# A change to a kernel

A Trainium2 kernel in raw Bass. Each change is traced through the code before it is run; then its result is given, and at the end why.

## The inputs

From the reference program:

~~~python
kernel_name = 'mk_conv_preact_d4_conv_nchw8_r2_9cd7cc'
~~~

The reference program's inputs, by name, type and shape:

~~~text
x: float32 [16, 8, 256, 256]
L1_conv_ln_gamma: float32 [128]
L1_conv_ln_beta: float32 [128]
L1_conv_in_proj_w: float32 [512, 128]
L1_conv_conv_w: float32 [256, 1, 4]
L1_conv_conv_b: float32 [256]
L1_conv_x_proj_w: float32 [72, 256]
L1_conv_dt_proj_w: float32 [256, 8]
L1_conv_dt_proj_b: float32 [256]
L1_conv_A_log: float32 [256, 32]
L1_conv_D: float32 [256]
L1_conv_out_proj_w: float32 [128, 256]
L2_conv_weight: float32 [8, 8, 3, 3]
L2_conv_bias: float32 [8]
L3_conv_weight: float32 [8, 8, 3, 3]
L3_conv_bias: float32 [8]
~~~

## The kernel

This version passes the check below. Parts that the changes do not touch are left out, as marked.

~~~python
from contextlib import ExitStack
import concourse.bass as bass
from concourse import mybir
F32 = mybir.dt.float32
BF16 = mybir.dt.bfloat16
ALU = mybir.AluOpType
ACT = mybir.ActivationFunctionType
P = 128
B, C, H, W = 16, 8, 256, 256
R = 4
TH, TW = H // R, W // R
L = TH * TW
BAND = H // (P // C)
NB = H // BAND
BANDS = BAND // R
T = 512
NC = L // T
TROWS = T // TW
CB = T // W
DI = 256
NH = DI // P
S = 32
DTR = 8
TAPS = 4
PAD = TAPS - 1
XR = 2 * S + DTR
ER = 2 * 3 * C
BORDER = -2.0
EPS = 1e-5
RING = 2
# ... lines 31 to 82 stand in the diff
    with ExitStack() as ctx:
        def sb(name, shape, dt=F32):
            return ctx.enter_context(nc.sbuf_tensor(name, shape, dt))
        def ps(name, shape):
            return ctx.enter_context(nc.psum_tensor(name, shape, F32))
        def sem(name):
            return ctx.enter_context(nc.semaphore(name))
        center_m = sb("center_m", [P, P])
        mean_m = sb("mean_m", [P, P])
        ident = sb("ident", [P, P])
        group_m = sb("group_m", [P, P])
        group_z = sb("group_z", [P, P])
        halo_keep = sb("halo_keep", [P, 4])
        select = sb("select", [3 * S, S * P], BF16)
        w_x = sb("w_x", [P, TAPS, DI])
        w_z = sb("w_z", [P, DI])
        w_xp = sb("w_xp", [P, NH, XR])
        w_dt = sb("w_dt", [2 * S + DTR, DI])
        w_out = sb("w_out", [P, NH, P])
        conv_bias = sb("conv_bias", [P, NH])
        dt_bias = sb("dt_bias", [P, NH])
# ... lines 104 to 107 left out
        w_main = [sb(f"w_main{n}", [P, 3, P]) for n in range(2)]
        w_edge = [sb(f"w_edge{n}", [ER + 1, P]) for n in range(2)]
        eps_col = sb("eps_col", [P, 1])
# ... lines 111 to 113 left out
        x1 = sb("x1", [P, L])
        z = sb("z", [P, L])
        padded = sb("padded", [P, NB + 2, W + 2])
        edge = sb("edge", [2 * S, 2, T])
        stats = sb("stats", [P, 4, NC, 6])
        mv = sb("mv", [P, 4, 2])
        g_mean = sb("g_mean", [P, 4])
        g_dev = sb("g_dev", [P, 4])
        g_var = sb("g_var", [P, 4])
        g_log = sb("g_log", [P, 4])
# ... lines 124 to 127 left out
        g1 = sb("g1", [P, T])
        x2 = sb("x2", [P, 2, T])
        u_ln = sb("u_ln", [P, PAD + T])
        cen = sb("cen", [P, T])
        sq = sb("sq", [P, T])
        rstd = sb("rstd", [P, T])
        xz = sb("xz", [P, 2, NH, T])
        xc = sb("xc", [P, 2, NH, T])
        zs = sb("zs", [P, 2, NH, T])
        dt = sb("dt", [P, 2, NH, T])
        dtx = sb("dtx", [P, 2, NH, T])
        rest = sq[0:2 * S, :]
        parts = sb("parts", [2 * S, 3, T], BF16)
        dt_rows = cen
        b_parts = sb("b_parts", [3 * S, 2, T], BF16)
        c_parts = sb("c_parts", [3 * S, 2, T], BF16)
# ... lines 144 to 155 stand in the diff
        select_in = sem("select_in")
# ... lines 157 to 164 stand in the diff
        x1_in = sem("x1_patch_in")
        st = sem("group_stats")
        gs = sem("group_norm_steps")
        ga = sem("group_rstd")
        g1_done = sem("g1_done")
        base_done = sem("x1_plus_g1")
        x2_out = sem("x2_chunk_out")
# ... lines 172 to 179 left out
        silu_done = sem("silu_done")
        hi_done = sem("part_hi")
# ... lines 182 to 188 left out
        b_cast = sem("b_broadcast")
        c_cast = sem("c_broadcast")
        u_made = sem("state_input")
        a_made = sem("decay")
        c_copied = sem("c_copied")
        h_done = sem("h_done")
        kept = sem("carry_kept")
        hc_done = sem("hc_done")
        summed = sem("y_summed")
        skip_done = sem("y_plus_skip")
# ... lines 199 to 209 stand in the diff
            if name in ("raw_first", "x1_first"):
                return ("raw_first", "x1_first").index(name)
            if name in ("z0_last", "z1_last"):
                return 2 + 3 * B + ("z0_last", "z1_last").index(name)
            return b * 3 + 2 + ("joint", "z1", "x1").index(name)
# ... lines 215 to 224 stand in the diff
            at = c * S + s - n
# ... lines 226 to 232 stand in the diff
        def _(sp):
            def load(dst, src):
                sp.dma_start(dst, src).then_inc(weights_in, 16)
# ... lines 236 to 274 left out
            def load_x1(number):
                sp.wait_ge(x1_rows_out, number * (BANDS * 16) + BANDS * 16)
# ... lines 277 to 279 left out
            def move_parts(b, c):
                sp.wait_ge(lo_done, chunk(b, c + 1))
# ... lines 282 to 295 stand in the diff
            def z_source(k):
                return x2_dram.rearrange("t p w -> t (p w)").rearrange("(g l) (m v) -> l m g v", l=BANDS, v=W)[k]
            def load_edge(b, n, k, conv="conv"):
# ... lines 299 to 312 stand in the diff
                        sp.dma_start(out_rows(image, k * R + r), rows).then_inc(stored, 16)
            def out_rows(image, r):
                return out[bass.ds(image, 1)].rearrange("o c (g r) w -> r (o c) g w", r=BAND)[r]
            sp.wait_ge(setup_p, SETUP_P)
            sp.wait_ge(setup_v, SETUP_V)
# ... lines 318 to 325 left out
            sp.sem_inc(stored, BAND * 16)
            with sp.Fori(0, B) as b:
                image_ahead, image_behind = sp.snap((b + 1) % B), sp.snap((b + (B - 1)) % B)
                for c in range(NC):
                    for s in range(S):
# ... lines 331 to 340 stand in the diff
                        if (c, s) == X1_LOAD:
                            sp.wait_ge(base_done, chunk(b, NC - 1))
                            load_x1(b + 1)
                        for n in range(2):
                            if (c, s) == PADDED_AT[n]:
# ... lines 346 to 357 stand in the diff
                    load_edge(B, n, k, "conv_last")
            store_output(B, B - 1, "conv_last")
            sp.wait_ge(stored, (B + 2) * BAND * 16)
        @block.gpsimd
        def _(pool):
            pool.memset(w_edge[0][:, :], 0.0).then_inc(edge_zero, 1)
            pool.memset(w_edge[1][:, :], 0.0).then_inc(edge_zero, 1)
            pool.memset(raw[:, :, :], 0.0).then_inc(setup_p, 1)
# ... lines 366 to 377 stand in the diff
            pool.tensor_tensor(x2[:, 0], x1[:, 0:T], g1[:, :], ALU.add).then_inc(base_done, 1)
            scale_tokens(0, -1)
# ... lines 380 to 394 left out
        def _(act):
            act.preload_act_table_set(LOG_EXP)
            act.wait_ge(weights_in, N_WEIGHTS * 16)
            act.activation(a_neg[:, :], a_neg[:, :], ACT.Exp).then_inc(setup_a, 1)
            act.wait_ge(select_in, 16)
            act.activation(select[:, :], x1[0:3 * S, :], ACT.Copy).then_inc(setup_a, 1)
# ... lines 401 to 418 stand in the diff
                    act.activation(u_ln[:, 0:PAD], u_ln[:, T:T + PAD], ACT.Copy).then_inc(carry_u, 1)
                else:
                    act.memzero(u_ln[:, 0:PAD]).then_inc(carry_u, 1)
                act.wait_ge(carry_u, chunk(b, c + 1))
                act.wait_ge(scaled, chunk(b, c + 1))
# ... lines 424 to 454 stand in the diff
            def keep(b, c, s):
                act.wait_ge(h_done, state(b, c, s, NH))
                act.activation(carry[:, :, s:s + 1], h[:, s % RING, :, T - 1:T], ACT.Copy).then_inc(kept, 1)
# ... lines 458 to 474 left out
            with act.Fori(0, B) as b:
                for c in range(NC):
                    act.wait_ge(dt_done, chunk(b, c))
# ... lines 478 to 490 stand in the diff
                            centered(b, c)
                        if s == VAR + 1:
                            token_rstd(b, c)
# ... lines 494 to 512 stand in the diff
                                group_rstd(b, name)
            group_rstd(B, "z0_last")
            group_rstd(B, "z1_last")
        @block.tensor
        def _(pe):
            pe.wait_ge(weights_in, N_WEIGHTS * 16)
            pe.wait_ge(setup_v, SETUP_V)
# ... lines 520 to 532 stand in the diff
                group_product(b, name, lambda n: mv[:, n, 0:1])
            def group_var(b, name):
                pe.wait_ge(gs, norm_number(b, name) * GS + 4)
                take_scratch(b, "gn_var", name)
                group_product(b, name, lambda n: g_var[:, n:n + 1])
# ... lines 538 to 611 stand in the diff
                for c in range(NC):
                    pe.wait_ge(parts_in, chunk(b, c, 6 * 16))
                    for s in range(S):
# ... lines 615 to 635 stand in the diff
            def own(ins):
                nonlocal steps
# ... lines 638 to 668 left out
            def group_local(b, name):
                lo, hi = NORMS[name]
                dve.wait_ge(st, norm_number(b, name) + 1)
                dve.memset(spare[:, :], 0.0)
                for n in range(lo, hi):
                    last = dve.bn_aggr(mv[:, n, :], stats[:, n, :, :])
                last.then_inc(gs, 1)
# ... lines 676 to 684 stand in the diff
                dve.wait_ge(gs, at + 3)
                dve.tensor_tensor(g_var[:, lo:hi], g_dev[:, lo:hi], mv[:, lo:hi, 1], ALU.add).then_inc(gs, 1)
            def group_shift(b, name):
                lo, hi = NORMS[name]
# ... lines 689 to 708 left out
            def dilate(number, k, step):
# ... lines 710 to 731 left out
                elif step == 5 + has_halo:
                    ins = dve.tensor_tensor(vmax[:, :, 0:W].rearrange("p r (q w) -> p r q w", q=R),
                                            top.rearrange("p r (w q) -> p r q w", q=R),
                                            raw[:, k * R + 1:(k + 1) * R + 1, :].rearrange("p r (w q) -> p r q w", q=R),
                                            ALU.add)
                else:
                    return
# ... lines 739 to 745 stand in the diff
                normed(Z0 + n, padded[:, 1:NB + 1, 1:W + 1].rearrange("p g (w q) -> p g q w", q=R),
# ... lines 747 to 759 stand in the diff
            def make_u(b, c, s):
                if s == 0:
                    dve.wait_ge(dtx_done, chunk(b, c))
                dve.wait_ge(b_cast, state(b, c, s))
                dve.wait_ge(h_done, state(b, *behind(c, s, RING), NH))
                dve.tensor_tensor(u_in[:, s % RING], dtx[:, c % 2],
                                  b_ps[:, s % 2:s % 2 + 1, :].broadcast_to([P, NH, T]), ALU.mult).then_inc(u_made, 1)
            def scan(b, c, s):
                r = s % RING
                dve.wait_ge(hc_done, state(b, *behind(c, s, RING)))
                if (c or s >= RING) and (c < NC - 1 or s < RING):
                    dve.wait_ge(kept, kept_state(b, *behind(c, s, RING)))
                dve.wait_ge(u_made, state(b, c, s))
# ... lines 773 to 783 stand in the diff
            def softplus_sum(b, c):
                dve.wait_ge(ln_done, chunk(b, c + 1))
                dve.tensor_tensor(dt[:, (c + 1) % 2], xz[:, 0], xz[:, 1], ALU.add).then_inc(dt_done, 1)
            def dt_times_x(b, c):
                dve.wait_ge(dt_done, chunk(b, c + 1))
# ... lines 789 to 811 stand in the diff
            halo_scales(0)
            for k in range(BANDS):
                for step in range(len(DIL_SLOTS)):
                    dilate(0, k, step)
            dve.wait_ge(x1_in, C * 16)
            for k in range(NC):
                last = x1_stats(k)
# ... lines 819 to 830 left out
            with dve.Fori(0, B) as b:
                make_u(b, 0, 0)
                for c in range(NC):
                    for s in range(S):
# ... lines 835 to 851 stand in the diff
                                dve.wait_ge(raw_in, (b + 2) * 3 * 16)
                            raw_stats(s - RAW_STATS[1])
                        if c == Z_STATS[0] and 0 <= s - Z_STATS[1] < NC:
                            if s == Z_STATS[1]:
                                dve.wait_ge(z_in, (b + 1) * BANDS * 16)
                            last = z_stats(Z0, s - Z_STATS[1])
# ... lines 858 to 860 left out
                        if c == X1_STATS[0] and 0 <= s - X1_STATS[1] < NC:
                            if s == X1_STATS[1]:
                                dve.wait_ge(x1_in, (b + 2) * C * 16)
                            last = x1_stats(s - X1_STATS[1])
# ... lines 865 to 874 left out
                        for n in range(2):
                            if PADDED_AT[n] == (c, s):
# ... lines 877 to 891 stand in the diff
            last.then_inc(st, 1)
            for n, name in enumerate(("z0_last", "z1_last")):
                group_local(B, name)
# ... lines 895 to 899 left out
def tables():
# ... lines 901 to 903 left out
    group_z = (in_comb[:, None] == in_comb[None, :]) / 32
# ... lines 905 to 933 left out
    for n, (w, bias) in enumerate(((L2_conv_weight, L2_conv_bias), (L3_conv_weight, L3_conv_bias))):
# ... lines 935 to 953 left out
~~~

## The check

Each version is built for the chip and then run in the instruction-level simulator with its race detector on. The run must end, and the outputs must be finite and agree with the reference within bounds. A version can fail by a data race, a semaphore race, a deadlock, NaN or inf, wrong values, a read of memory that it has not written, or a refusal by the build. The simulator fills memory that was never written with NaN and refuses most reads of bytes that still belong to an earlier tile.

## Change 1, to the kernel above

~~~diff
--- before.py
+++ after.py
@@ -31,52 +31,57 @@
 LAG = 3
 GS = 5
 LOG_EXP = "natural_log_exp_and_others"
-CENTER, VAR, OUT, XPROJ = 0, 2, 4, 19
-X_AT, Z_AT, DT_AT = (6, 9), (12, 14), (22, 24)
-BLOCKS = (16, 26, 29)
+CENTER, VAR, OUT = 0, 2, 4
+X_AT, Z_AT = ((5, 6, 7, 8), (10, 11, 12, 13)), ((15,), (17,))
+XPROJ, DT_AT = (20, 21), ((24,), (26,))
+SKIP, GATE, RESIDUAL, STORE_X2, BASE = OUT - 2, OUT - 1, OUT + 1, OUT + 2, OUT + 5
+SILU = Z_AT[-1][-1] + 2
+SOFTPLUS = DT_AT[-1][-1] + 2
+MOVE_PARTS = XPROJ[-1] + 5
+PLACES = ((14, 16, 18, 19), (22, 23, 25, 27), (29, 31, S + 2, S + 2))
 CONV_AT = {}
 for n, places in enumerate((((1, 0), (1, 1), (1, 2), (2, 0), (2, 1), (2, 2), (3, 0), (3, 1)),
-                            ((4, 1), (4, 2), (5, 0), (5, 1), (5, 2), (6, 0), (7, 0), (7, 1)))):
+                            ((4, 0), (4, 1), (4, 2), (5, 0), (5, 1), (5, 2), (6, 0), (7, 0)))):
     for k, (c, place) in enumerate(places):
-        CONV_AT[n, k] = (c, BLOCKS[place])
-MEAN_AT = {"joint": (0, 26), "z1": (3, 29), "x1": (6, 26)}
-VAR_AT = {"joint": (0, 28), "z1": (4, 16), "x1": (6, 28)}
-DIL_SLOTS = (1, 4, 8, 12, 15, 19, 22)
-PADDED_AT = ((0, 31), (4, 19))
-RAW_STATS, Z_STATS, X1_STATS = (0, 6), (0, 18), (6, 18)
-BASE, X1_LOAD = 8, (6, 9)
+        CONV_AT[n, k] = [c * S + s for s in PLACES[place]]
+MEAN_AT = {"joint": (0, 22), "z1": (3, 30), "x1": (6, 24)}
+VAR_AT = {"joint": (0, 24), "z1": (4, 2), "x1": (6, 26)}
+DIL_SLOTS = (6, 8, 10, 12, 15, 17, 19)
+PADDED_AT = ((0, 27), (4, 5))
+LOAD_Z = (0, STORE_X2 + 1)
+RAW_STATS, Z_STATS, X1_STATS = (0, 6), (0, 14), (6, 16)
+X1_LOAD = (6, BASE + 1)
 RAW, Z0, Z1, X1 = range(4)
 NORMS = {"raw_first": (RAW, RAW + 1), "x1_first": (X1, X1 + 1), "joint": (RAW, Z0 + 1), "z1": (Z1, Z1 + 1),
          "x1": (X1, X1 + 1), "z0_last": (Z0, Z0 + 1), "z1_last": (Z1, Z1 + 1)}
 def tensor_extras(c, s):
-    work = []
-    for name, at in (("center", CENTER), ("var", VAR), ("xproj", XPROJ)):
-        if s == at:
-            work.append((1, (name, c)))
-    if s == OUT and c > 0:
-        work.append((1, ("out", c - 1)))
+    at_state = {("center", c): [CENTER], ("var", c): [VAR], ("out", c): [OUT, OUT], ("xproj", c): XPROJ}
     for half in range(NH):
-        if s in (X_AT[half], X_AT[half] + 1):
-            work.append((s - X_AT[half], ("x", c, half)))
-        if s == Z_AT[half]:
-            work.append((1, ("z", c, half)))
-        if s == DT_AT[half]:
-            work.append((1, ("dt", c, half)))
-    for (n, k), (at_c, at_s) in CONV_AT.items():
-        if at_c == c and s in (at_s, at_s + 1):
-            work.append((s - at_s, ("conv", n, k)))
+        at_state["x", c, half] = X_AT[half]
+        at_state["z", c, half] = Z_AT[half]
+        at_state["dt", c, half] = DT_AT[half]
+    work = [(part, use) for use, states in at_state.items() for part, at in enumerate(states) if at == s]
+    for (n, k), states in CONV_AT.items():
+        work += [(part, ("conv", n, k)) for part, at in enumerate(states) if at == c * S + s]
     for name in MEAN_AT:
         if MEAN_AT[name] == (c, s):
-            work.append((1, ("gn_mean", name)))
+            work.append((0, ("gn_mean", name)))
         if VAR_AT[name] == (c, s):
-            work.append((1, ("gn_var", name)))
+            work.append((0, ("gn_var", name)))
     return work
+def n_parts(use):
+    return {"x": TAPS, "conv": 4, "conv_last": 4, "out": NH, "out_last": NH, "xproj": NH}.get(use[0], 1)
+def bank_of(use):
+    return 0 if use[0] in ("center", "var", "x", "z", "xproj", "dt") else 1
 FIRST_USES = [("gn_mean", "raw_first"), ("gn_var", "raw_first"), ("gn_mean", "x1_first"), ("gn_var", "x1_first"),
               ("center", -1), ("var", -1), ("x", -1, 0), ("x", -1, 1), ("z", -1, 0), ("z", -1, 1), ("xproj", -1),
               ("dt", -1, 0), ("dt", -1, 1)]
-USES = [use for c in range(NC) for s in range(S) for part, use in tensor_extras(c, s) if part] + [("out", NC - 1)]
-LAST_USES = ([("gn_mean", "z0_last"), ("gn_var", "z0_last")] + [("conv_last", 0, k) for k in range(NC)]
+BODY_USES = [use for c in range(NC) for s in range(S) for part, use in tensor_extras(c, s)
+             if part == n_parts(use) - 1]
+LAST_USES = ([("out_last", 0), ("gn_mean", "z0_last"), ("gn_var", "z0_last")] + [("conv_last", 0, k) for k in range(NC)]
              + [("gn_mean", "z1_last"), ("gn_var", "z1_last")] + [("conv_last", 1, k) for k in range(NC)])
+BY_BANK = [[[use for use in uses if bank_of(use) == bank] for uses in (FIRST_USES, BODY_USES, LAST_USES)]
+           for bank in range(2)]
 def build(nc, x, scan_w, conv_w, const, out):
     x1_dram = nc.dram_tensor("x1_dram", (C, TH, R, R, TW), F32, kind="Internal").ap()
     x2_dram = nc.dram_tensor("x2_dram", (TH, P, TW), F32, kind="Internal").ap()
@@ -144,12 +149,13 @@
         u_in = sb("u_in", [P, RING, NH, T])
         h = sb("h", [P, RING, NH, T])
         hc = sb("hc", [P, RING, NH, T])
+        a = sb("a", [P, RING, NH, T])
         c_sb = sb("c_sb", [P, RING, T])
         carry = sb("carry", [P, NH, S])
-        scratch = ps("scratch", [P, T])
+        proj_ps = ps("proj_ps", [P, T])
+        side_ps = ps("side_ps", [P, T])
         b_ps = ps("b_ps", [P, 2, T])
-        c_ps = ps("c_ps", [P, T])
-        a_ps = ps("a_ps", [P, NH, T])
+        c_ps = ps("c_ps", [P, 2, T])
         y_ps = ps("y_ps", [P, NH, T])
         weights_in = sem("weights_in")
         edge_zero = sem("edge_weights_zero")
@@ -157,8 +163,10 @@
         setup_v = sem("setup_v")
         setup_a = sem("setup_a")
         setup_p = sem("setup_p")
-        filled = sem("scratch_filled")
-        emptied = sem("scratch_emptied")
+        proj_filled = sem("proj_ps_filled")
+        proj_emptied = sem("proj_ps_emptied")
+        side_filled = sem("side_ps_filled")
+        side_emptied = sem("side_ps_emptied")
         raw_in = sem("raw_in")
         dil = sem("dilation_steps")
         x1_rows_out = sem("x1_rows_out")
@@ -199,11 +207,12 @@
         gated = sem("y_gated")
         block = ctx.enter_context(nc.Block())
         def used(b, *use):
-            if use in FIRST_USES:
-                return FIRST_USES.index(use) + 1
-            if use in LAST_USES:
-                return len(FIRST_USES) + B * len(USES) + LAST_USES.index(use) + 1
-            return b * len(USES) + len(FIRST_USES) + USES.index(use) + 1
+            first, body, last = BY_BANK[bank_of(use)]
+            if use in first:
+                return first.index(use) + 1
+            if use in last:
+                return len(first) + B * len(body) + last.index(use) + 1
+            return b * len(body) + len(first) + body.index(use) + 1
         def read(b, *use):
             return used(b, *use) + 1
         def norm_number(b, name):
@@ -215,10 +224,10 @@
         def chunk(b, c, n=1):
             return (b * NC + (c + 1)) * n
         def state(b, c, s, n=1):
-            return (b * (NC * S) + (c * S + s + 1 + RING)) * n
+            return (b * (NC * S) + (c * S + s + 1 + LAG)) * n
         def start_ahead(engine, *semaphores, n=1):
             for semaphore in semaphores:
-                engine.sem_inc(semaphore, RING * n)
+                engine.sem_inc(semaphore, LAG * n)
         def kept_state(b, c, s):
             return b * ((NC - 1) * S) + (c * S + s + 1)
         def behind(c, s, n):
@@ -226,7 +235,7 @@
             return at // S, at % S
         N_WEIGHTS = 33
         SETUP_V = 4 + TAPS + 2 * (9 + 6)
-        SETUP_P = 4
+        SETUP_P = 8
         DIL_AT = [4 + 6 * (k + 1) + 1 + (k == BANDS - 1) for k in range(BANDS)]
         DIL = DIL_AT[-1]
         @block.sync
@@ -282,14 +291,16 @@
                 for k in range(3):
                     for rows, to in ((slice(0, S), b_parts), (slice(S, 2 * S), c_parts)):
                         sp.dma_start(to[k * S:(k + 1) * S, (c + 1) % 2, :], parts[rows, k, :]).then_inc(parts_in, 16)
-            def store_x2(b, c):
-                sp.wait_ge(emptied, read(b, "out", c))
-                if c == 0:
+            def store_x2(b, use):
+                c = use[1]
+                sp.wait_ge(side_emptied, read(b, *use))
+                if c == 1:
                     sp.wait_ge(z_in, b * (BANDS * 16) + BANDS * 16)
-                sp.dma_start(x2_dram[c * TROWS:(c + 1) * TROWS].rearrange("t p w -> p t w"),
-                             x2[:, c % 2].rearrange("p (t w) -> p t w", w=TW)).then_inc(x2_out, 16)
+                at = (c - 1) % NC
+                sp.dma_start(x2_dram[at * TROWS:(at + 1) * TROWS].rearrange("t p w -> p t w"),
+                             x2[:, (c + 1) % 2].rearrange("p (t w) -> p t w", w=TW)).then_inc(x2_out, 16)
             def load_z(b):
-                sp.wait_ge(x2_out, b * (NC * 16) + 16)
+                sp.wait_ge(x2_out, chunk(b, 0, 16) + 16)
                 for k in range(BANDS):
                     sp.dma_start(z[k * C * R:(k + 1) * C * R, :].rearrange("p (g w) -> p g w", g=NB),
                                  z_source(k)).then_inc(z_in, 16)
@@ -299,14 +310,14 @@
                 if k < 2:
                     sp.wait_ge(padded_done, b * 2 + n + 1)
                 else:
-                    sp.wait_ge(filled, used(b, conv, n, k - 2))
+                    sp.wait_ge(side_filled, used(b, conv, n, k - 2))
                 for dw in range(3):
                     sp.dma_start(edge[dw * C:(dw + 1) * C, k % 2, :].rearrange("p (g w) -> p g w", w=W),
                                  padded[P - C * R + R - 1:P:R, CB * k:CB * (k + 1), dw:dw + W]).then_inc(edge_in[k % 2], 16)
                     sp.dma_start(edge[(3 + dw) * C:(4 + dw) * C, k % 2, :].rearrange("p (g w) -> p g w", w=W),
                                  padded[0:C * R:R, CB * k + 2:CB * (k + 1) + 2, dw:dw + W]).then_inc(edge_in[k % 2], 16)
             def store_output(b, image, conv="conv"):
-                sp.wait_ge(emptied, read(b, conv, 1, NC - 1))
+                sp.wait_ge(side_emptied, read(b, conv, 1, NC - 1))
                 for k in range(BANDS):
                     for r in range(R):
                         rows = raw[k * C * R + r:(k + 1) * C * R:R, 1:BAND + 1, :]
@@ -331,10 +342,11 @@
                         if (c, s) == (0, 0):
                             sp.wait_ge(stored, b * (BAND * 16) + BAND * 16)
                             load_raw(image_ahead)
+                        if s == STORE_X2:
+                            store_x2(b, ("out", c))
+                        if (c, s) == LOAD_Z:
                             load_z(b)
-                        if s == OUT + 2 and c > 0:
-                            store_x2(b, c - 1)
-                        if s == 24:
+                        if s == MOVE_PARTS:
                             move_parts(b, c)
                         if s == DIL_SLOTS[-1] and 1 <= c <= BANDS:
                             store_x1_rows(b + 1, c - 1)
@@ -346,12 +358,12 @@
                                 load_edge(b, n, 0)
                                 load_edge(b, n, 1)
                             for k in range(2, NC):
-                                if CONV_AT[n, k - 2] == (c, s - 1):
+                                if CONV_AT[n, k - 2][-1] + 1 == c * S + s:
                                     load_edge(b, n, k)
-                        if CONV_AT[1, NC - 1] == (c, s - 2):
+                        if CONV_AT[1, NC - 1][-1] + 2 == c * S + s:
                             store_output(b, image_behind)
-                store_x2(b, NC - 1)
             sp.wait_ge(stored, (B + 1) * BAND * 16)
+            store_x2(B, ("out_last", 0))
             load_z(B)
             for n in range(2):
                 for k in range(NC):
@@ -366,12 +378,14 @@
             pool.memset(padded[:, :, :], 0.0).then_inc(setup_p, 1)
             pool.memset(edge[:, :, :], 1.0).then_inc(setup_p, 1)
             pool.memset(z[:, :], 0.0).then_inc(setup_p, 1)
+            for nothing in (xc[:, 1], zs[:, 1], x2[:, 1, :], hc[:, :, :, :]):
+                pool.memset(nothing, 0.0).then_inc(setup_p, 1)
             def scale_tokens(b, c):
                 pool.wait_ge(rstd_done, chunk(b, c + 1))
                 pool.tensor_tensor(cen[:, :], cen[:, :], rstd[:, :], ALU.mult).then_inc(scaled, 1)
             def make_base(b, c):
                 pool.wait_ge(g1_done, chunk(b, c + 1))
-                pool.wait_ge(x2_out, chunk(b, c, 16))
+                pool.wait_ge(x2_out, chunk(b, c, 16) + 16)
                 at = (c + 1) % NC
                 pool.tensor_tensor(x2[:, at % 2], x1[:, at * T:(at + 1) * T], g1[:, :], ALU.add).then_inc(base_done, 1)
             pool.wait_ge(g1_done, 1)
@@ -401,18 +415,18 @@
             act.wait_ge(setup_v, 1)
             def group_rstd(b, name):
                 lo, hi = NORMS[name]
-                act.wait_ge(filled, used(b, "gn_var", name))
-                act.activation(g_log[:, lo:hi], scratch[:, 0:hi - lo], ACT.Ln, bias=eps_col[:, :]).then_inc(emptied, 1)
-                act.wait_ge(emptied, read(b, "gn_var", name))
+                act.wait_ge(side_filled, used(b, "gn_var", name))
+                act.activation(g_log[:, lo:hi], side_ps[:, 0:hi - lo], ACT.Ln, bias=eps_col[:, :]).then_inc(side_emptied, 1)
+                act.wait_ge(side_emptied, read(b, "gn_var", name))
                 act.activation(g_rstd[:, lo:hi], g_log[:, lo:hi], ACT.Exp, scale=-0.5).then_inc(ga, 1)
             def centered(b, c):
-                act.wait_ge(filled, used(b, "center", c))
-                act.activation(cen[:, :], scratch[:, :], ACT.Copy)
-                act.activation(sq[:, :], scratch[:, :], ACT.Square).then_inc(emptied, 1)
+                act.wait_ge(proj_filled, used(b, "center", c))
+                act.activation(cen[:, :], proj_ps[:, :], ACT.Copy)
+                act.activation(sq[:, :], proj_ps[:, :], ACT.Square).then_inc(proj_emptied, 1)
             def token_rstd(b, c):
-                act.wait_ge(filled, used(b, "var", c))
-                act.activation(rstd[:, :], scratch[:, :], ACT.Ln, bias=eps_col[:, :]).then_inc(emptied, 1)
-                act.wait_ge(emptied, read(b, "var", c))
+                act.wait_ge(proj_filled, used(b, "var", c))
+                act.activation(rstd[:, :], proj_ps[:, :], ACT.Ln, bias=eps_col[:, :]).then_inc(proj_emptied, 1)
+                act.wait_ge(proj_emptied, read(b, "var", c))
                 act.activation(rstd[:, :], rstd[:, :], ACT.Exp, scale=-0.5).then_inc(rstd_done, 1)
             def layer_norm(b, c):
                 if (c + 1) % NC:
@@ -424,31 +438,31 @@
                 act.activation(u_ln[:, PAD:], cen[:, :], ACT.Identity, bias=beta[:, :],
                                scale=gamma[:, :]).then_inc(u_done, 1)
             def copy_x(b, c, half):
-                act.wait_ge(filled, used(b, "x", c, half))
-                act.activation(xz[:, 0, half], scratch[:, :], ACT.Identity,
-                               bias=conv_bias[:, half:half + 1]).then_inc(emptied, 1)
+                act.wait_ge(proj_filled, used(b, "x", c, half))
+                act.activation(xz[:, 0, half], proj_ps[:, :], ACT.Identity,
+                               bias=conv_bias[:, half:half + 1]).then_inc(proj_emptied, 1)
             def copy_z(b, c, half):
-                act.wait_ge(filled, used(b, "z", c, half))
-                act.activation(xz[:, 1, half], scratch[:, :], ACT.Copy).then_inc(emptied, 1)
+                act.wait_ge(proj_filled, used(b, "z", c, half))
+                act.activation(xz[:, 1, half], proj_ps[:, :], ACT.Copy).then_inc(proj_emptied, 1)
             def silus(b, c):
-                act.wait_ge(emptied, read(b, "z", c, NH - 1))
+                act.wait_ge(proj_emptied, read(b, "z", c, NH - 1))
                 act.activation(xc[:, (c + 1) % 2], xz[:, 0], ACT.Silu)
                 act.activation(zs[:, (c + 1) % 2], xz[:, 1], ACT.Silu).then_inc(silu_done, 1)
                 act.preload_act_table_set(LOG_EXP)
             def split_hi(b, c):
-                act.wait_ge(filled, used(b, "xproj", c))
-                act.activation(dt_rows[2 * S:XR, :], scratch[2 * S:XR, :], ACT.Copy)
-                act.activation(parts[:, 0, :], scratch[0:2 * S, :], ACT.Copy).then_inc(hi_done, 1)
+                act.wait_ge(proj_filled, used(b, "xproj", c))
+                act.activation(dt_rows[2 * S:XR, :], proj_ps[2 * S:XR, :], ACT.Copy)
+                act.activation(parts[:, 0, :], proj_ps[0:2 * S, :], ACT.Copy).then_inc(hi_done, 1)
             def split_mid(b, c):
-                act.wait_ge(emptied, read(b, "xproj", c))
+                act.wait_ge(proj_emptied, read(b, "xproj", c))
                 act.activation(parts[:, 1, :], rest[:, :], ACT.Copy).then_inc(mid_done, 1)
             def softplus_in(b, c, half):
-                act.wait_ge(filled, used(b, "dt", c, half))
-                act.activation(xz[:, 0, half], scratch[:, :], ACT.Abs, bias=dt_bias[:, half:half + 1])
-                act.activation(xz[:, 1, half], scratch[:, :], ACT.Relu,
-                               bias=dt_bias[:, half:half + 1]).then_inc(emptied, 1)
+                act.wait_ge(proj_filled, used(b, "dt", c, half))
+                act.activation(xz[:, 0, half], proj_ps[:, :], ACT.Abs, bias=dt_bias[:, half:half + 1])
+                act.activation(xz[:, 1, half], proj_ps[:, :], ACT.Relu,
+                               bias=dt_bias[:, half:half + 1]).then_inc(proj_emptied, 1)
             def softplus_log(b, c):
-                act.wait_ge(emptied, read(b, "dt", c, NH - 1))
+                act.wait_ge(proj_emptied, read(b, "dt", c, NH - 1))
                 act.activation(xz[:, 0], xz[:, 0], ACT.Exp, scale=-1.0).then_inc(exp_done, 1)
                 act.wait_ge(exp_done, chunk(b, c + 1))
                 act.activation(xz[:, 0], xz[:, 0], ACT.Ln, bias=1.0).then_inc(ln_done, 1)
@@ -478,13 +492,13 @@
                     for s in range(S):
                         r = s % RING
                         for half in range(NH):
-                            act.wait_ge(h_done, state(b, *behind(c, s, 1), NH) - (NH - 1 - half))
+                            act.wait_ge(h_done, state(b, *behind(c, s, RING), NH) - (NH - 1 - half))
                             at = half * S + s
-                            act.activation(a_ps[:, half], dt[:, c % 2, half], ACT.Exp,
+                            act.activation(a[:, r, half], dt[:, c % 2, half], ACT.Exp,
                                            scale=a_neg[:, at:at + 1]).then_inc(a_made, 1)
                         act.wait_ge(c_cast, state(b, c, s))
                         act.wait_ge(hc_done, state(b, *behind(c, s, RING)))
-                        act.activation(c_sb[:, r], c_ps[:, :], ACT.Copy).then_inc(c_copied, 1)
+                        act.activation(c_sb[:, r], c_ps[:, s % 2], ACT.Copy).then_inc(c_copied, 1)
                         if (c or s) and (c < NC - 1 or s == 0):
                             keep(b, *behind(c, s, 1))
                         if s == CENTER + 1:
@@ -494,19 +508,19 @@
                         if s == VAR + 2:
                             layer_norm(b, c)
                         for half in range(NH):
-                            if s == X_AT[half] + 2:
+                            if s == X_AT[half][-1] + 1:
                                 copy_x(b, c, half)
-                            if s == Z_AT[half] + 1:
+                            if s == Z_AT[half][-1] + 1:
                                 copy_z(b, c, half)
-                            if s == DT_AT[half] + 1:
+                            if s == DT_AT[half][-1] + 1:
                                 softplus_in(b, c, half)
-                        if s == Z_AT[-1] + 1:
+                        if s == SILU:
                             silus(b, c)
-                        if s == XPROJ + 1:
+                        if s == XPROJ[-1] + 1:
                             split_hi(b, c)
-                        if s == XPROJ + 3:
+                        if s == XPROJ[-1] + 3:
                             split_mid(b, c)
-                        if s == DT_AT[-1] + 1:
+                        if s == SOFTPLUS:
                             softplus_log(b, c)
                         for name in VAR_AT:
                             if VAR_AT[name] == (c, s - 1):
@@ -520,13 +534,13 @@
             pe.wait_ge(setup_a, 2)
             pe.wait_ge(setup_p, SETUP_P)
             def take_scratch(b, *use):
-                pe.wait_ge(emptied, used(b, *use))
+                pe.wait_ge(proj_emptied if bank_of(use) == 0 else side_emptied, used(b, *use))
             def group_product(b, name, rhs):
                 lo, hi = NORMS[name]
                 for n in range(lo, hi):
-                    mm = pe.matmul(scratch[:, n - lo:n - lo + 1], (group_z if n in (Z0, Z1) else group_m)[:, :],
+                    mm = pe.matmul(side_ps[:, n - lo:n - lo + 1], (group_z if n in (Z0, Z1) else group_m)[:, :],
                                    rhs(n), start=True, stop=True, skip_group_check=True)
-                mm.then_inc(filled, 1)
+                mm.then_inc(side_filled, 1)
             def group_mean(b, name):
                 pe.wait_ge(gs, norm_number(b, name) * GS + 1)
                 take_scratch(b, "gn_mean", name)
@@ -538,74 +552,83 @@
             def center(b, c):
                 pe.wait_ge(g1_done, chunk(b, c + 1))
                 take_scratch(b, "center", c)
-                pe.matmul(scratch[:, :], center_m[:, :], g1[:, :], start=True, stop=True).then_inc(filled, 1)
+                pe.matmul(proj_ps[:, :], center_m[:, :], g1[:, :], start=True, stop=True).then_inc(proj_filled, 1)
             def variance(b, c):
                 take_scratch(b, "var", c)
-                pe.matmul(scratch[:, :], mean_m[:, :], sq[:, :], start=True, stop=True).then_inc(filled, 1)
-            def project_x(b, c, half, part):
-                if part == 0:
+                pe.matmul(proj_ps[:, :], mean_m[:, :], sq[:, :], start=True, stop=True).then_inc(proj_filled, 1)
+            def project_x(b, c, half, tap):
+                if tap == 0:
                     pe.wait_ge(u_done, chunk(b, c + 1))
                     take_scratch(b, "x", c, half)
-                for k in range(part * TAPS // 2, (part + 1) * TAPS // 2):
-                    mm = pe.matmul(scratch[:, :], w_x[:, k, half * P:(half + 1) * P], u_ln[:, k:k + T],
-                                   start=(k == 0), stop=(k == TAPS - 1), skip_group_check=True)
-                if part:
-                    mm.then_inc(filled, 1)
+                mm = pe.matmul(proj_ps[:, :], w_x[:, tap, half * P:(half + 1) * P], u_ln[:, tap:tap + T],
+                               start=(tap == 0), stop=(tap == TAPS - 1), skip_group_check=True)
+                if tap == TAPS - 1:
+                    mm.then_inc(proj_filled, 1)
             def project_z(b, c, half):
                 take_scratch(b, "z", c, half)
-                pe.matmul(scratch[:, :], w_z[:, half * P:(half + 1) * P], u_ln[:, PAD:],
-                          start=True, stop=True).then_inc(filled, 1)
-            def x_proj(b, c):
-                pe.wait_ge(silu_done, chunk(b, c + 1))
-                take_scratch(b, "xproj", c)
-                for half in range(NH):
-                    mm = pe.matmul(scratch[0:XR, :], w_xp[:, half, :], xc[:, (c + 1) % 2, half],
-                                   start=(half == 0), stop=(half == NH - 1))
-                mm.then_inc(filled, 1)
+                pe.matmul(proj_ps[:, :], w_z[:, half * P:(half + 1) * P], u_ln[:, PAD:],
+                          start=True, stop=True).then_inc(proj_filled, 1)
+            def x_proj(b, c, half):
+                if half == 0:
+                    pe.wait_ge(silu_done, chunk(b, c + 1))
+                    take_scratch(b, "xproj", c)
+                mm = pe.matmul(proj_ps[0:XR, :], w_xp[:, half, :], xc[:, (c + 1) % 2, half],
+                               start=(half == 0), stop=(half == NH - 1), skip_group_check=True)
+                if half == NH - 1:
+                    mm.then_inc(proj_filled, 1)
             def dt_proj(b, c, half):
                 pe.wait_ge(hi_done, chunk(b, c + 1))
                 take_scratch(b, "dt", c, half)
-                pe.matmul(scratch[:, :], w_dt[2 * S:XR, half * P:(half + 1) * P], dt_rows[2 * S:XR, :],
-                          start=True, stop=True).then_inc(filled, 1)
-            def out_proj(b, c):
-                pe.wait_ge(gated, chunk(b, c))
-                take_scratch(b, "out", c)
-                for half in range(NH):
-                    mm = pe.matmul(scratch[:, :], w_out[:, half, :], xc[:, c % 2, half],
-                                   start=(half == 0), stop=(half == NH - 1))
-                mm.then_inc(filled, 1)
+                pe.matmul(proj_ps[:, :], w_dt[2 * S:XR, half * P:(half + 1) * P], dt_rows[2 * S:XR, :],
+                          start=True, stop=True).then_inc(proj_filled, 1)
+            def out_proj(b, use, half):
+                c = use[1]
+                if half == 0:
+                    pe.wait_ge(gated, chunk(b, c))
+                    take_scratch(b, *use)
+                mm = pe.matmul(side_ps[:, :], w_out[:, half, :], xc[:, (c + 1) % 2, half],
+                               start=(half == 0), stop=(half == NH - 1), skip_group_check=True)
+                if half == NH - 1:
+                    mm.then_inc(side_filled, 1)
             def sum_states(b, c, s):
                 pe.wait_ge(hc_done, state(b, c, s))
-                if s == 0 and c:
-                    pe.wait_ge(skip_done, chunk(b, c - 1, NH))
                 for half in range(NH):
+                    if s == 0:
+                        pe.wait_ge(skip_done, chunk(b, c, NH) - (NH - 1 - half))
                     mm = pe.matmul(y_ps[:, half], ident[:, :], hc[:, s % RING, half],
                                    start=(s == 0), stop=(s == S - 1), skip_group_check=True)
                 mm.then_inc(summed, 1)
             def convolve(b, use, part):
                 _, n, k = use
-                out_rows = scratch[:, :].rearrange("p (g w) -> p g w", w=W)
                 if part == 0:
                     pe.wait_ge(padded_done, b * 2 + n + 1)
                     take_scratch(b, *use)
-                for dw in ((0, 1), (2,))[part]:
-                    pe.matmul(out_rows, w_main[n][:, dw, :], padded[:, 1 + CB * k:1 + CB * (k + 1), dw:dw + W],
-                              start=(dw == 0), stop=False, skip_group_check=True)
-                if part:
+                if part < 3:
+                    pe.matmul(side_ps[:, :].rearrange("p (g w) -> p g w", w=W), w_main[n][:, part, :],
+                              padded[:, 1 + CB * k:1 + CB * (k + 1), part:part + W],
+                              start=(part == 0), stop=False, skip_group_check=True)
+                else:
                     pe.wait_ge(edge_in[k % 2], b * (NC * 6 * 16) + ((n * NC + k) // 2 + 1) * (6 * 16))
-                    pe.matmul(scratch[:, :], w_edge[n][:, :], edge[0:ER + 1, k % 2, :],
-                              start=False, stop=True, skip_group_check=True).then_inc(filled, 1)
+                    pe.matmul(side_ps[:, :], w_edge[n][:, :], edge[0:ER + 1, k % 2, :],
+                              start=False, stop=True, skip_group_check=True).then_inc(side_filled, 1)
             def extra(b, part, use):
                 name, *at = use
-                if name == "conv":
+                if name in ("conv", "conv_last"):
                     convolve(b, use, part)
+                elif name in ("out", "out_last"):
+                    out_proj(b, use, part)
                 elif name == "x":
                     project_x(b, *at, part)
+                elif name == "xproj":
+                    x_proj(b, *at, part)
                 else:
-                    {"center": center, "var": variance, "z": project_z, "xproj": x_proj, "dt": dt_proj,
-                     "out": out_proj, "gn_mean": group_mean, "gn_var": group_var}[name](b, *at)
+                    {"center": center, "var": variance, "z": project_z, "dt": dt_proj,
+                     "gn_mean": group_mean, "gn_var": group_var}[name](b, *at)
+            for half in range(NH):
+                mm = pe.matmul(y_ps[:, half], ident[:, :], hc[:, 0, half], start=True, stop=False,
+                               skip_group_check=True)
             for use in FIRST_USES:
-                for part in ((0, 1) if use[0] == "x" else (1,)):
+                for part in range(n_parts(use)):
                     extra(0, part, use)
             start_ahead(pe, b_cast, c_cast, summed)
             with pe.Fori(0, B) as b:
@@ -615,21 +638,16 @@
                         sel = select[:, s * P:(s + 1) * P]
                         pe.wait_ge(u_made, state(b, *behind(c, s, 2)))
                         pe.matmul(b_ps[:, s % 2], sel, b_parts[:, c % 2, :], start=True, stop=True).then_inc(b_cast, 1)
-                        pe.wait_ge(c_copied, state(b, *behind(c, s, 1)))
-                        pe.matmul(c_ps[:, :], sel, c_parts[:, c % 2, :], start=True, stop=True).then_inc(c_cast, 1)
-                        if c or s >= LAG:
-                            sum_states(b, *behind(c, s, LAG))
+                        pe.wait_ge(c_copied, state(b, *behind(c, s, 2)))
+                        pe.matmul(c_ps[:, s % 2], sel, c_parts[:, c % 2, :], start=True, stop=True).then_inc(c_cast, 1)
+                        sum_states(b, *behind(c, s, LAG))
                         for part, use in tensor_extras(c, s):
                             extra(b, part, use)
-                for s in range(S - LAG, S):
-                    sum_states(b, NC - 1, s)
-                out_proj(b, NC - 1)
+            for s in range(LAG):
+                sum_states(B, *behind(0, s, LAG))
             for use in LAST_USES:
-                if use[0] == "conv_last":
-                    convolve(B, use, 0)
-                    convolve(B, use, 1)
-                else:
-                    extra(B, 1, use)
+                for part in range(n_parts(use)):
+                    extra(B, part, use)
         @block.vector
         def _(dve):
             steps = 0
@@ -676,9 +694,9 @@
             def group_deviation(b, name):
                 lo, hi = NORMS[name]
                 at = norm_number(b, name) * GS
-                dve.wait_ge(filled, used(b, "gn_mean", name))
-                dve.tensor_copy(g_mean[:, lo:hi], scratch[:, 0:hi - lo]).then_inc(emptied, 1)
-                dve.wait_ge(emptied, read(b, "gn_mean", name))
+                dve.wait_ge(side_filled, used(b, "gn_mean", name))
+                dve.tensor_copy(g_mean[:, lo:hi], side_ps[:, 0:hi - lo]).then_inc(side_emptied, 1)
+                dve.wait_ge(side_emptied, read(b, "gn_mean", name))
                 dve.tensor_tensor(g_dev[:, lo:hi], mv[:, lo:hi, 0], g_mean[:, lo:hi], ALU.subtract).then_inc(gs, 1)
                 dve.wait_ge(gs, at + 2)
                 dve.tensor_tensor(g_dev[:, lo:hi], g_dev[:, lo:hi], g_dev[:, lo:hi], ALU.mult).then_inc(gs, 1)
@@ -739,7 +757,7 @@
                 dilation_step(number, at, ins)
             def make_g1(b, c):
                 at = (c + 2) % NC
-                dve.wait_ge(filled, used(b, "center", c))
+                dve.wait_ge(proj_filled, used(b, "center", c))
                 dve.wait_ge(base_done, chunk(b, c + 1))
                 normed(X1, g1[:, :], x1[:, at * T:(at + 1) * T]).then_inc(g1_done, 1)
             def pad(b, n):
@@ -747,13 +765,13 @@
                        z[:, :].rearrange("p (g q w) -> p g q w", g=NB, q=R)).then_inc(padded_done, 1)
             def add_conv(b, use):
                 _, n, k = use
-                dve.wait_ge(filled, used(b, *use))
+                dve.wait_ge(side_filled, used(b, *use))
                 block_z = z[:, k * T:(k + 1) * T].rearrange("p (g q w) -> p g q w", g=CB, q=R)
                 block_o = raw[:, 1 + CB * k:1 + CB * (k + 1), :].rearrange("p g (w q) -> p g q w", q=R)
-                dve.tensor_tensor(block_o if n else block_z, scratch[:, :].rearrange("p (g w q) -> p g q w", g=CB, q=R),
-                                  block_z, ALU.add).then_inc(emptied, 1)
+                dve.tensor_tensor(block_o if n else block_z, side_ps[:, :].rearrange("p (g w q) -> p g q w", g=CB, q=R),
+                                  block_z, ALU.add).then_inc(side_emptied, 1)
                 if n == 0:
-                    dve.wait_ge(emptied, read(b, *use))
+                    dve.wait_ge(side_emptied, read(b, *use))
                     last = z_stats(Z1, k)
                     if k == NC - 1:
                         last.then_inc(st, 1)
@@ -773,11 +791,11 @@
                 for half in range(NH):
                     dve.wait_ge(a_made, state(b, c, s, NH) - (NH - 1 - half))
                     start = carry[:, half, s:s + 1] if c else 0.0
-                    dve.tensor_tensor_scan(h[:, r, half], a_ps[:, half], u_in[:, r, half], start,
+                    dve.tensor_tensor_scan(h[:, r, half], a[:, r, half], u_in[:, r, half], start,
                                            ALU.mult, ALU.add).then_inc(h_done, 1)
             def split_rest(b, c):
                 dve.wait_ge(hi_done, chunk(b, c + 1))
-                dve.tensor_tensor(rest[:, :], scratch[0:2 * S, :], parts[:, 0, :], ALU.subtract).then_inc(emptied, 1)
+                dve.tensor_tensor(rest[:, :], proj_ps[0:2 * S, :], parts[:, 0, :], ALU.subtract).then_inc(proj_emptied, 1)
             def split_lo(b, c):
                 dve.wait_ge(mid_done, chunk(b, c + 1))
                 dve.tensor_tensor(parts[:, 2, :], rest[:, :], parts[:, 1, :], ALU.subtract).then_inc(lo_done, 1)
@@ -789,23 +807,27 @@
                 dve.wait_ge(silu_done, chunk(b, c + 1))
                 at = (c + 1) % 2
                 dve.tensor_tensor(dtx[:, at], dt[:, at], xc[:, at], ALU.mult).then_inc(dtx_done, 1)
-            def gate(b, c):
-                dve.wait_ge(summed, state(b, c, S - 1))
+            def add_skip(b, c):
                 for half in range(NH):
-                    dve.scalar_tensor_tensor(out=xc[:, c % 2, half], in0=xc[:, c % 2, half],
+                    dve.wait_ge(summed, state(b, *behind(c, 0, 1)))
+                    dve.scalar_tensor_tensor(out=xc[:, (c + 1) % 2, half], in0=xc[:, (c + 1) % 2, half],
                                              scalar=d_skip[:, half:half + 1], in1=y_ps[:, half],
                                              op0=ALU.mult, op1=ALU.add).then_inc(skip_done, 1)
+            def gate(b, c):
                 dve.wait_ge(skip_done, chunk(b, c, NH))
-                dve.tensor_tensor(xc[:, c % 2], xc[:, c % 2], zs[:, c % 2], ALU.mult).then_inc(gated, 1)
-            def residual(b, c):
-                dve.wait_ge(filled, used(b, "out", c))
-                dve.wait_ge(base_done, chunk(b, c))
-                dve.tensor_tensor(x2[:, c % 2], x2[:, c % 2], scratch[:, :], ALU.add).then_inc(emptied, 1)
+                dve.tensor_tensor(xc[:, (c + 1) % 2], xc[:, (c + 1) % 2], zs[:, (c + 1) % 2],
+                                  ALU.mult).then_inc(gated, 1)
+            def residual(b, use):
+                c = use[1]
+                dve.wait_ge(side_filled, used(b, *use))
+                dve.tensor_tensor(x2[:, (c + 1) % 2], x2[:, (c + 1) % 2], side_ps[:, :],
+                                  ALU.add).then_inc(side_emptied, 1)
             dve.wait_ge(raw_in, 3 * 16)
             for k in range(NC):
                 last = raw_stats(k)
             last.then_inc(st, 1)
-            dve.sem_inc(emptied, 1)
+            dve.sem_inc(proj_emptied, 1)
+            dve.sem_inc(side_emptied, 1)
             group_local(0, "raw_first")
             group_deviation(0, "raw_first")
             group_shift(0, "raw_first")
@@ -835,17 +857,19 @@
                         if s + 1 < S or c + 1 < NC:
                             make_u(b, *behind(c, s, -1))
                         scan(b, c, s)
-                        if s == OUT - 2 and c > 0:
-                            gate(b, c - 1)
-                        if s == OUT + 1 and c > 0:
-                            residual(b, c - 1)
-                        if s == XPROJ + 2:
+                        if s == SKIP:
+                            add_skip(b, c)
+                        if s == GATE:
+                            gate(b, c)
+                        if s == RESIDUAL:
+                            residual(b, ("out", c))
+                        if s == XPROJ[-1] + 2:
                             split_rest(b, c)
-                        if s == XPROJ + 4:
+                        if s == XPROJ[-1] + 4:
                             split_lo(b, c)
-                        if s == DT_AT[-1] + 2:
+                        if s == SOFTPLUS + 1:
                             softplus_sum(b, c)
-                        if s == DT_AT[-1] + 3:
+                        if s == SOFTPLUS + 2:
                             dt_times_x(b, c)
                         if c == RAW_STATS[0] and 0 <= s - RAW_STATS[1] < NC:
                             if s == RAW_STATS[1]:
@@ -877,15 +901,16 @@
                                 pad(b, n)
                         if 1 <= c <= BANDS and s in DIL_SLOTS:
                             dilate(b + 1, c - 1, DIL_SLOTS.index(s))
-                        for (n, k), (at_c, at_s) in CONV_AT.items():
-                            if (at_c, at_s + 2) == (c, s):
+                        for (n, k), states in CONV_AT.items():
+                            if states[-1] + 1 == c * S + s:
                                 add_conv(b, ("conv", n, k))
                                 if (n, k) == (0, NC - 1):
                                     group_local(b, "z1")
                         if s == S - 1:
                             make_g1(b, c)
-                gate(b, NC - 1)
-                residual(b, NC - 1)
+            add_skip(B, 0)
+            gate(B, 0)
+            residual(B, ("out_last", 0))
             dve.wait_ge(z_in, (B + 1) * BANDS * 16)
             for k in range(NC):
                 last = z_stats(Z0, k)
~~~

### Trace

1. Hunks in order.
 - Constants: slots are re-timed, and `CONV_AT` becomes lists of flat state numbers.
 - Uses: split over `proj_ps` and `side_ps`, with `n_parts`, `bank_of`, `BY_BANK`.
 - Buffers: `a` [P,2,2,512] fp32 in SBUF, `c_ps` with two banks, `a_ps` and `scratch` gone.
 - Semaphores: `filled`/`emptied` become two pairs.
 - Numbering: `used` counts per bank; `state` and `start_ahead` use LAG=3 instead of RING=2; `SETUP_P` is 8.
 - Sync: `store_x2` now runs every chunk at s=6 and `load_z` at (0,7).
 - Pool: four more memsets; `make_base` waits 16 more on `x2_out`.
 - Act: bank renames; decay goes into `a`; `c_ps[:, s % 2]`.
 - Tensor: one part per state; `sum_states` unconditional; three sums after the loop.
 - Vector: scan reads `a`; `gate` is split into `add_skip` and `gate`; `residual` loses its `base_done` wait.

2. PSUM room. proj 1, side 1, `b_ps` 2, `c_ps` 2, `y_ps` 2 banks: 8 of 8. It fits. In SBUF `a` adds 8 KiB per partition; the full total cannot be formed because lines 104-107, 111-113 and 124-127 are left out, though the printed buffers leave room.

3. Setup count. Four old memsets plus `xc[:,1]`, `zs[:,1]`, `x2[:,1]`, `hc` make 8, which is `SETUP_P = 8`. The tensor engine waits for it before its first reading of `hc`. These are the values that the imaginary states -3, -2, -1 use.

4. Does the `x2_out` count hold? The old `make_base(0,0)` waited for 16 before any store, so a start of 16 exists in left-out lines. Now `make_base(0,0)` waits `chunk(0,0,16)+16` = 32, which is the start plus the store at (0,6). `load_z(0)` also waits for 32. At the end `load_z(B)` wants (B·8+1)·16+16, and B·8+1 stores plus the start give exactly that.

5. `residual` without `base_done`. At chunk c it uses `x2[:, (c+1)%2]`, filled by the base of chunk c-2. `make_g1` at the end of chunk c-1 waits `base_done` on the same queue, for that base or a later one. The removed wait is covered.

6. Decay ring. Act writes `a[:, r, half]` after `h_done` for state s-2, half by half. The scan that read the slot increments `h_done`. The scan waits `a_made` for its own half. `c_ps[:, s % 2]` is rewritten after `c_copied` of s-2. Both rings have two slots and a distance of two.

7. `skip_done`. `add_skip(0,0)` increments twice, to 2 = `chunk(0,0,2)`. PE sums state (0,0) in iteration 3 and waits for 1, then 2. DVE reaches `add_skip` at s=2 after `make_u` of state 3, which needs `b_cast` of iteration 3; PE issues that matmul before the sum. No cycle arises.

8. Now the `summed` count. `start_ahead(pe, b_cast, c_cast, summed)` stands unchanged as context, and `start_ahead` now does `engine.sem_inc(semaphore, LAG * n)`, so `summed` starts at 3. `state(0,0,j)` = j+4: the values 1, 2, 3 name states -3, -2, -1. In the old code the first sum was state 0 (`if c or s >= LAG`), the start was 2 and `state` was j+3; sum 0 gave 3, exact. In the new code `sum_states(b, *behind(c, s, LAG))` runs at s=0 for state -3 as well, and each ends in `mm.then_inc(summed, 1)`. After sum j the value is 3 + (j+3) + 1 = j+7. State -3: 4, which already names state 0. State -1: 6. State 0: 7, where `state(0)` is 4. States -3 to -1 are counted twice, and nothing resets this between images. At the end the total is B·256+6 while `state(B,-1)` is B·256+3.

9. Who is let through early? First `add_skip`: `dve.wait_ge(summed, state(b, *behind(c, 0, 1)))` wants 3 at (0,0), met by the start alone. Is `y_ps` still safe? On DVE the `make_u` of state 3 comes before it in iteration 2 and waits `b_cast` = `state(3)`. PE raises that in iteration 3, behind the sum of state -1 in iteration 2. The Trainium skill's TensorE page says that matmuls complete in program order, so this read is ordered. A middle chunk works alike: `b_cast` of (c,3) follows the sum of c·32-1. After the loop, `add_skip(B,0)` wants B·256+3, but `summed` reaches that with sum j = B·256-4, the last sum inside the loop. The three sums after it, B·256-3 to B·256-1, are then unordered with DVE's reading of `y_ps`; no later `b_cast` covers them. PE writes bank `y_ps` while DVE may read it: a race and a bank conflict in printed lines alone.

10. Could another wait cover the tail? DVE's last scan needs the last `b_cast`, issued in PE iteration (7,31), before the sum of B·256-4. `make_g1(b, 7)` waits `proj_filled` for the center of chunk 7, from s=0. The next DVE operations are `add_skip(B, 0)` directly. The two last sums wait `hc_done` of states produced after DVE's last scans, so PE is likely still behind. Nothing closes it.

11. The `hc` ring. State s and s-2 share `hc[:, s % RING]`. The producer's loop is in left-out lines (380-394), so its wait cannot be quoted. Whatever threshold on `summed` it holds, the value is now three sums ahead. PE sums s-2 in iteration s+1, after `b_cast` and `c_cast` of s+1, whereas the product of state s needs only `h_done` and `c_copied` of s, hence `b_cast` of s+1 at most. For s=0: the product into `hc[:, 0]` can meet PE's reading of `hc[:, 0]` for state -2. If that wait is on `summed` at distance two, it wants 2 and the start of 3 satisfies it. This race would show in the first states.

12. Remaining places, briefly. `xc[:, 1]` is rewritten by `silus(0,0)` at s=19 after z's `proj_filled`, which follows `out_proj` on PE. Both bank semaphores get one DVE increment at the start. The new `a` and `proj_ps` operands are legal for Act, DVE and PE.

13. Weighing. No deadlock appears, since the counts are too high rather than too low. The early passes leave PE's reads of `hc` (from the first states, resting on an unseen wait) and PE's last writes of `y_ps` (printed lines) unordered. The race detector should report this before values are compared. The forecast is a data race.

Verdict before the run: it fails with a data race (chance of passing: 6 in 100).

### Result

The version failed with a data race.

~~~text
RaceCondition: Single-core race (core 0)
WRITE(hc) without proper synchronization with prior op READ(hc) which is PE instruction #30, but this WRITE is only synchronized with PE instructions through #28.
Prior Instruction I-7289 :  PE Matmult wait:S[hc_done]>=R[PE_tmp_7262] out=[dt.float32@y_ps_set:[[1024, 128], [1, 512]]] in=[dt.float32@hc_set:[[2048, 128], [1, 512]], dt.float32@ident_set:[[128, 128], [1, 128]]] start_tensor_calc=False stop_tensor_calc=False tile_size=(128, 128) tile_position=(0, 0) 
Current Instruction I-698 :  PL TensorTensor wait:S[y_summed]>=R[Pool_tmp_695] out=[dt.float32@hc_set:[[2048, 128], [1, 1024]]] in=[dt.float32@h_set:[[2048, 128], [1, 1024]], dt.float32@c_sb_set:[[1024, 128], [0, 2], [1, 512]]] op=AluOpType.mult  update:S[hc_done]++1
~~~

## Trying a fix

Steps 8 and 11 found it: the Pool write I-698 to `hc` waits on `y_summed`, yet is ordered only through PE #28, while I-7289, #30, still reads `hc`. The repair must count states -3 to -1 once: their sums now run, so the head start goes.

~~~diff
--- before.py
+++ after.py
@@ -631,5 +631,5 @@
                 for part in range(n_parts(use)):
                     extra(0, part, use)
-            start_ahead(pe, b_cast, c_cast, summed)
+            start_ahead(pe, b_cast, c_cast)
             with pe.Fori(0, B) as b:
                 for c in range(NC):
~~~

From 0, the sum of state j leaves `summed` at j+4, exactly `state(j)`. A distance-two wait for state 0 then needs the sum of -2, and `add_skip(B, 0)` needs all three tail sums, ending at B·256+3. No cycle shows: sum s-2 needs only earlier products. `b_cast` and `c_cast` keep their starts, having no imaginary broadcasts. The Pool loop is left out, and another fault, such as in the first `x2_dram` store, may have been hidden. Chance of passing: 87 in 100.

The patched version passed the check.

The pass confirms the one-line repair in the simulator (the patched version was not run on a chip). It cures the fault: dropping the start adds only the order that the counts name, and nothing of the change is given up. In the forecast, "sum s-2 needs only earlier products" is false: a chunk's first sum also waits for `skip_done`, and each sum stands behind its iteration's `u_made` and `c_copied` waits. No cycle follows.

## Why change 1 failed

By its count alone, a wait for a state's sum protects only if the start plus the increments raised before that sum stay below the number that `state` gives. In change 1 the value before sum j is already j + 6, and `state` gives j + 4. The old code began sums at state 0 with a start of 2 and `state` = j + 3, so it was exact. A chip would be exposed too: the Trainium skill's overview says engines run in parallel and synchronise only through semaphores, so Pool may overwrite before PE reads (not run).

The trace in hindsight. The forecast before the change was run, a data race, was right. Step 8 decided it, and step 11 named the reported pair, though conditionally, since Pool's product loop is left out; the message settles which semaphore that wait uses, but its number stays unprinted.

Step 1 is wrong in "one part per state": `("out", c): [OUT, OUT]` puts both halves into one state, and the last entry of `PLACES` puts two convolution parts at `S + 2`. The verdict does not rest on it.

The second race, `add_skip(B, 0)` on `y_ps`, was not reported. Its wait for B·256+3 is met at sum B·256-4 in the failing version. In the patched version the same value arrives only at sum B·256-1, so that race is gone too.

To carry over. When a pipelined loop is changed to run its lagged work for imaginary earlier states, recount each semaphore's start plus its real increments against the numbering function. A semaphore those extra trips already raise must not also be started ahead for the same trips, unless the numbers waited for are raised to match.
